# A change to a kernel

A Trainium2 kernel in Tile for eight cores. Each change is traced through the code before it is run; then its result is given, and at the end why.

## The inputs

From the reference program:

~~~python
kernel_name = 'mk_xattn_ffn_d1_seqx_r8_a5a2f4'
~~~

The reference program's inputs, by name, type and shape, before any split over the cores:

~~~text
x: bfloat16 [4, 256, 256]
ctx_512: bfloat16 [4, 512, 64]
L0_xattn_Wq: bfloat16 [256, 256]
L0_xattn_Wkv_expand: bfloat16 [512, 64]
L0_xattn_Wout: bfloat16 [256, 256]
L0_ffn_gate_w: bfloat16 [16, 256]
L0_ffn_w_gate: bfloat16 [16, 256, 176]
L0_ffn_w_up: bfloat16 [16, 256, 176]
L0_ffn_w_down: bfloat16 [16, 176, 256]
L0_ffn_sw_gate: bfloat16 [256, 352]
L0_ffn_sw_up: bfloat16 [256, 352]
L0_ffn_sw_down: bfloat16 [352, 256]
~~~

## The kernel

This version passes the check below.

~~~python
from contextlib import ExitStack
import ml_dtypes
import numpy as np
import concourse.bass as bass
from concourse import mybir
F32 = mybir.dt.float32
BF = mybir.dt.bfloat16
ALU = mybir.AluOpType
ACT = mybir.ActivationFunctionType
BIG = 3.0e38
E = mybir.EngineType
def input_shard_spec():
    b = (("core_a", "core_b"), None, None)
    return {"x": b, "ctx_512": b}
def _consts():
    bf = ml_dtypes.bfloat16
    p = np.arange(128)
    bundle = np.zeros((128, 8 + 256), np.float32)
    bundle[:, 0:8] = p[:, None] // 16 == np.arange(8)[None, :]
    for eg in range(2):
        for e in range(16):
            bundle[e, 8 + eg * 128:8 + (eg + 1) * 128] = 8 * eg + p // 16 == e
    mask = np.zeros((128, 2, 64), np.float32)
    for h in range(2):
        mask[:, h, :] = p[:, None] <= 2 * np.arange(64)[None, :] + h
    amat = np.zeros((128, 8, 8, 128), np.float32)
    for c in range(8):
        b, h = c // 2, c % 2
        for r in range(8):
            rb, rh = r // 2, r % 2
            if rb < b:
                amat[:, c, r, :] = 1.0
            elif rb == b:
                amat[:, c, r, :] = 2 * p[:, None] + rh < 2 * p[None, :] + h
    return np.eye(128).astype(bf), bundle.astype(bf), mask.astype(bf), amat.reshape(128, 8, 1024).astype(bf)
def kernel(tc, ins, outs):
    nc = tc.nc
    x, ctx = ins["x"], ins["ctx_512"]
    wq, wkv, wo = ins["L0_xattn_Wq"], ins["L0_xattn_Wkv_expand"], ins["L0_xattn_Wout"]
    gw, wg, wu, wd = ins["L0_ffn_gate_w"], ins["L0_ffn_w_gate"], ins["L0_ffn_w_up"], ins["L0_ffn_w_down"]
    sg, su, sd = ins["L0_ffn_sw_gate"], ins["L0_ffn_sw_up"], ins["L0_ffn_sw_down"]
    out = outs[0]
    c_i, c_b, c_mask, c_a = _consts()
    d_i = nc.inline_tensor(c_i, name="cident")
    d_b = nc.inline_tensor(c_b, name="cbundle")
    d_mask = nc.inline_tensor(c_mask, name="cmask")
    d_a = nc.inline_tensor(c_a, name="camat")
    with ExitStack() as es:
        cp = es.enter_context(tc.sbuf_pool(name="cst", bufs=1))
        lp = es.enter_context(tc.sbuf_pool(name="loop", bufs=2))
        psT = es.enter_context(tc.psum_pool(name="psT", bufs=2))
        psB = es.enter_context(tc.psum_pool(name="psB", bufs=4))
        psO = es.enter_context(tc.psum_pool(name="psO", bufs=1))
        es.enter_context(tc.manual_schedule(engines={E.PE, E.Activation, E.DVE, E.Pool, E.SP}))
        def sb(shape, dt, name):
            return cp.tile(shape, dt, name=name)
        def tr_bank():
            return psT.tile([128, 1024], BF, name="tr")
        def big():
            return psB.tile([128, 512], F32, name="big")
        x2 = sb([128, 2, 256], BF, "x2")
        nc.sync.dma_start(out=x2[:], in_=x[0].rearrange("(i two) c -> i two c", two=2))
        ident = sb([128, 128], BF, "ident")
        nc.scalar.dma_start(out=ident[:], in_=d_i[:, :])
        wq_s = sb([128, 2, 256], BF, "wq_s")
        nc.sync.dma_start(out=wq_s[:], in_=wq.rearrange("(t p) c -> p t c", p=128))
        wkv_s = sb([128, 4, 64], BF, "wkv_s")
        nc.scalar.dma_start(out=wkv_s[:], in_=wkv.rearrange("(t p) c -> p t c", p=128))
        ctx_s = sb([128, 2, 64], BF, "ctx_s")
        nc.sync.dma_start(out=ctx_s[:], in_=ctx[0, 0:256, :].rearrange("(t p) c -> p t c", p=128))
        bun = sb([128, 264], BF, "bun")
        nc.sync.dma_start(out=bun[:], in_=d_b[:, :])
        hm = bun[:, 0:8]
        mask2 = sb([128, 2, 64], BF, "mask2")
        nc.sync.dma_start(out=mask2[:], in_=d_mask[:, :, :])
        gw_s = sb([16, 256], BF, "gw_s")
        nc.sync.dma_start(out=gw_s[:], in_=gw[:, :])
        wo_s = sb([128, 2, 256], BF, "wo_s")
        nc.sync.dma_start(out=wo_s[:], in_=wo.rearrange("(t p) c -> p t c", p=128))
        sg_s = sb([128, 2, 384], BF, "sg_s")
        su_s = sb([128, 2, 384], BF, "su_s")
        wgr = sb([128, 16, 352], BF, "wgr")
        wur = sb([128, 16, 352], BF, "wur")
        wg_s = sb([128, 2, 16, 176], BF, "wg_s")
        wu_s = sb([128, 2, 16, 176], BF, "wu_s")
        wd_s = sb([128, 25, 256], BF, "wd_s")
        eps = sb([128, 1], F32, "eps")
        nc.gpsimd.memset(eps[:], 1e-5)
        nc.scalar.preload_act_table_set("natural_log_exp_and_others")
        hsel = nc.vector.partition_id() % 2
        for t in (sg_s, su_s):
            nc.gpsimd.memset(t[:, :, 352:384], 0.0)
        nc.gpsimd.memset(wd_s[96:128, 24, :], 0.0)
        nc.sync.dma_start(out=sg_s[:, :, 0:352], in_=sg.rearrange("(p k) i -> p k i", k=2))
        nc.sync.dma_start(out=su_s[:, :, 0:352], in_=su.rearrange("(p k) i -> p k i", k=2))
        for g in range(2):
            for w_r, w in ((wgr, wg), (wur, wu)):
                nc.sync.dma_start(out=w_r[:, 8 * g:8 * g + 8, :], in_=w[8 * g:8 * g + 8].rearrange("e (p k) i -> p e (k i)", k=2))
        pid = nc.sync.partition_id()
        amat = sb([128, 8, 128], BF, "amat")
        nc.sync.dma_start(out=amat[:].rearrange("p a b -> p (a b)"), in_=d_a[:, bass.ds(pid, 1), :].rearrange("p o c -> p (o c)"))
        nc.sync.dma_start(out=wd_s[:, 22:24, :], in_=sd[0:256, :].rearrange("(j p) c -> p j c", p=128))
        nc.sync.dma_start(out=wd_s[0:96, 24, :], in_=sd[256:352, :])
        def load_wd(g):
            nc.sync.dma_start(
                out=wd_s[:, 11 * g:11 * g + 11, :],
                in_=wd[8 * g:8 * g + 8].rearrange("l (m j) c -> (l m) j c", m=16))
        load_wd(0)
        vaug = sb([128, 2, 16, 17], BF, "vaug")
        nc.gpsimd.memset(vaug[:, :, :, 16:17], 1.0)
        pt1 = [sb([128, 8, 128], BF, f"pt1_{i}") for i in range(2)]
        for i in range(2):
            nc.gpsimd.memset(pt1[i][:, :, 0:64], 0.0)
        wpad = sb([128, 128], BF, "wpad")
        nc.gpsimd.memset(wpad[:], 0.0)
        ones = sb([128, 128], BF, "ones")
        nc.gpsimd.memset(ones[:], 1.0)
        ls = sb([128, 20], F32, "ls")
        nc.gpsimd.memset(ls[:, 16:20], -BIG)
        t8 = sb([128, 8], F32, "t8")
        nc.gpsimd.memset(t8[:, 4:8], -BIG)
        def relayout(eng, w_s, w_r, e0, e1):
            o = w_s[:, :, e0:e1, :].rearrange("p k e i -> p e k i")
            i = w_r[:, e0:e1, :].rearrange("p e (k i) -> p e k i", k=2)
            (eng.copy if eng is nc.scalar else eng.tensor_copy)(o, i)
        for w_s, w_r in ((wg_s, wgr), (wu_s, wur)):
            for e0 in (0, 4):
                relayout(nc.gpsimd, w_s, w_r, e0, e0 + 4)
        relayout(nc.gpsimd, wg_s, wgr, 8, 12)
        def rstd(var, nm):
            lv = sb([128, 1], F32, nm + "lv")
            nc.scalar.activation(lv[:], var, ACT.Ln, bias=eps[:])
            rs = sb([128, 1], F32, nm + "rs")
            nc.scalar.activation(rs[:], lv[:], ACT.Exp, scale=-0.5)
            return rs
        xd = x2[:, bass.ds(hsel, 1), :].rearrange("p o c -> p (o c)")
        st1 = sb([128, 6], F32, "st1")
        nc.vector.bn_stats(st1[:], xd)
        xs = sb([128, 256], BF, "xs")
        nc.vector.tensor_copy(xs[:], xd)
        mv1 = sb([128, 2], F32, "mv1")
        nc.vector.bn_aggr(mv1[:], st1[:])
        rs1 = rstd(mv1[:, 1:2], "l1")
        xc = sb([128, 256], BF, "xc")
        nc.vector.tensor_scalar(xc[:], xs[:], mv1[:, 0:1], None, ALU.subtract)
        tq = tr_bank()
        for ot in range(2):
            for kt in range(2):
                nc.tensor.transpose(tq[:, kt * 256 + ot * 128:kt * 256 + ot * 128 + 128], wq_s[:, ot, kt * 128:(kt + 1) * 128], ident[:])
        tk = tr_bank()
        for i, src in enumerate((wkv_s[:, 0, :], wkv_s[:, 1, :], ctx_s[:, 0, :], ctx_s[:, 1, :], wkv_s[:, 2, :], wkv_s[:, 3, :])):
            nc.tensor.transpose(tk[0:64, i * 128:(i + 1) * 128], src, ident[:])
        wqT = sb([128, 2, 256], BF, "wqT")
        nc.scalar.copy(wqT[:].rearrange("p a b -> p (a b)"), tq[:, 0:512])
        dg1 = sb([128, 128], BF, "dg1")
        nc.vector.tensor_scalar(dg1[:], ident[:], rs1[:], None, ALU.mult)
        kvT = sb([64, 768], BF, "kvT")
        nc.vector.tensor_copy(kvT[:, 0:512], tk[0:64, 0:512])
        ctxT = kvT[:, 256:512]
        th = big()
        for kt in range(2):
            nc.tensor.matmul(th[:, kt * 128:(kt + 1) * 128], xc[:, kt * 128:(kt + 1) * 128], dg1[:], start=True, stop=True)
        kps = big()
        for t in range(2):
            nc.tensor.matmul(kps[:, t * 256:(t + 1) * 256], kvT[:, t * 128:(t + 1) * 128], ctxT, start=True, stop=True)
        hlT = sb([128, 2, 128], BF, "hlT")
        nc.vector.tensor_copy(hlT[:].rearrange("p a b -> p (a b)"), th[:, 0:256])
        kT = sb([128, 2, 256], BF, "kT")
        nc.scalar.copy(kT[:].rearrange("p a b -> p (a b)"), kps[:])
        qps = big()
        for ot in range(2):
            for kt in range(2):
                nc.tensor.matmul(qps[:, ot * 128:(ot + 1) * 128], wqT[:, kt, ot * 128:(ot + 1) * 128], hlT[:, kt, :], start=(kt == 0), stop=(kt == 1))
        mask = sb([128, 64], BF, "mask")
        nc.vector.tensor_copy(mask[:], mask2[:, bass.ds(hsel, 1), :].rearrange("p o c -> p (o c)"))
        qT = sb([128, 2, 128], BF, "qT")
        qx = sb([128, 2, 8, 128], BF, "qx")
        def expand(t, q4):
            nc.vector.tensor_tensor(
                qx[:, t, 4 * q4:4 * q4 + 4, :], qT[:, t, :].unsqueeze(1).broadcast_to([128, 4, 128]),
                hm[:, 4 * q4:4 * q4 + 4].unsqueeze(2).broadcast_to([128, 4, 128]), ALU.mult)
        nc.vector.tensor_copy(qT[:].rearrange("p a b -> p (a b)"), qps[:, 0:256])
        nc.scalar.copy(kvT[:, 512:768], tk[0:64, 512:768])
        oT = psO.tile([128, 16, 17], F32, name="oT")
        at = sb([128, 16, 16], BF, "at")
        atf = at[:].rearrange("p a b -> p (a b)")
        ri = sb([128, 16], F32, "ri")
        atT = sb([128, 2, 128], BF, "atT")
        woTB = sb([128, 2, 272], BF, "woTB")
        gT = sb([128, 2, 16], BF, "gT")
        xT = sb([128, 2, 128], BF, "xT")
        gsb = sb([128, 16], F32, "gsb")
        y = psO.tile([128, 272], F32, name="y")
        mb = mask[:].unsqueeze(1)
        pt0 = [sb([128, 8, 128], BF, f"pt0_{t}") for t in range(2)]
        ta = None
        def score(t, c):
            s = big()
            if c < 2:
                nc.tensor.matmul(s[:], kT[:, t, 0:128], qx[:, t, 4 * c:4 * c + 4, :].rearrange("p a b -> p (a b)"), start=True, stop=True)
                nc.scalar.activation(pt0[t][:, 4 * c:4 * c + 4, :].rearrange("p a b -> p (a b)"), s[:], ACT.Exp, scale=0.25)
            else:
                s3 = s[:].rearrange("p (a b) -> p a b", a=8)
                nc.tensor.matmul(s3, kT[:, t, 128:256], qx[:, t, :, 64:128], start=True, stop=True)
                nc.scalar.activation(pt1[t][:, :, 64:128], s3, ACT.Exp, scale=0.25)
        def causal(t, c):
            if c < 2:
                d = pt0[t][:, 4 * c:4 * c + 4, 0:64]
                nc.vector.tensor_tensor(d, d, mb.broadcast_to([128, 4, 64]), ALU.mult)
            else:
                d = pt1[t][:, :, 64:128]
                nc.vector.tensor_tensor(d, d, mb.broadcast_to([128, 8, 64]), ALU.mult)
        def pv(t):
            for j in range(8):
                h = 8 * t + j
                nc.tensor.matmul(oT[:, h, :], pt0[t][:, j, :], vaug[:, 0, h, :], start=True, stop=False)
                nc.tensor.matmul(oT[:, h, :], pt1[t][:, j, :], vaug[:, 1, h, :], start=False, stop=True)
        def norm(t):
            hs = slice(8 * t, 8 * t + 8)
            nc.vector.reciprocal(ri[:, hs], oT[:, hs, 16])
            nc.vector.tensor_tensor(at[:, hs, :], oT[:, hs, 0:16], ri[:, hs].unsqueeze(2).broadcast_to([128, 8, 16]), ALU.mult)
        expand(0, 0)
        score(0, 0)
        expand(0, 1)
        score(0, 1)
        vps = big()
        for t in range(2):
            nc.tensor.matmul(vps[:, t * 256:(t + 1) * 256], ctxT[:, t * 128:(t + 1) * 128], kvT[:, 512:768], start=True, stop=True)
        nc.vector.tensor_copy(vaug[:, :, :, 0:16], vps[:].rearrange("p (t h d) -> p t h d", t=2, h=16))
        expand(1, 0)
        score(0, 2)
        causal(0, 0)
        expand(1, 1)
        causal(0, 1)
        score(1, 0)
        tw = tr_bank()
        for ot in range(2):
            for kt in range(2):
                nc.tensor.transpose(tw[:, kt * 256 + ot * 128:kt * 256 + ot * 128 + 128], wo_s[:, ot, kt * 128:(kt + 1) * 128], ident[:])
        causal(0, 2)
        score(1, 1)
        tg = tr_bank()
        for kt in range(2):
            nc.tensor.transpose(tg[:, kt * 16:(kt + 1) * 16], gw_s[:, kt * 128:(kt + 1) * 128], ident[0:16, 0:16])
        for kt in range(2):
            nc.tensor.transpose(tg[:, 256 + kt * 128:256 + (kt + 1) * 128], xs[:, kt * 128:(kt + 1) * 128], ident[:])
        nc.vector.tensor_copy(gT[:].rearrange("p a b -> p (a b)"), tg[:, 0:32])
        score(1, 2)
        pv(0)
        causal(1, 0)
        norm(0)
        causal(1, 1)
        nc.scalar.copy(woTB[:, :, 0:256], tw[:, 0:512].rearrange("p (a b) -> p a b", a=2))
        nc.scalar.copy(xT[:].rearrange("p a b -> p (a b)"), tg[:, 256:512])
        bps = big()
        for ot in range(2):
            for ct in range(2):
                nc.tensor.matmul(bps[:, ot * 16:ot * 16 + 16], wo_s[:, ct, ot * 128:(ot + 1) * 128], gT[:, ct, :], start=(ct == 0), stop=(ct == 1))
        for ct in range(2):
            nc.tensor.matmul(bps[:, 32:48], ones[:], gT[:, ct, :], start=(ct == 0), stop=(ct == 1))
        ta = tr_bank()
        nc.tensor.transpose(ta[:, 0:128], atf[:, 0:128], ident[:])
        causal(1, 2)
        pv(1)
        nc.scalar.copy(woTB[:, :, 256:272], bps[:, 0:32].rearrange("p (a b) -> p a b", a=2))
        nc.scalar.copy(gsb[:], bps[:, 32:48])
        nc.scalar.copy(atT[:, 0, :], ta[:, 0:128])
        nc.tensor.matmul(y[:, 0:256], ident[:], xs[:], start=True, stop=False, skip_group_check=True)
        for kt in range(2):
            nc.tensor.matmul(y[:, 256:272], xT[:, kt, :], gT[:, kt, :], start=False, stop=False, skip_group_check=True)
        norm(1)
        nc.tensor.matmul(y[:], atT[:, 0, :], woTB[:, 0, :], start=False, stop=False, skip_group_check=True)
        nc.tensor.transpose(ta[:, 128:256], atf[:, 128:256], ident[:])
        nc.vector.tensor_copy(atT[:, 1, :], ta[:, 128:256])
        nc.tensor.matmul(y[:], atT[:, 1, :], woTB[:, 1, :], start=False, stop=True, skip_group_check=True)
        st2 = sb([128, 6], F32, "st2")
        nc.vector.bn_stats(st2[:], y[:, 0:256])
        mv2 = sb([128, 2], F32, "mv2")
        nc.vector.bn_aggr(mv2[:], st2[:])
        rs2 = rstd(mv2[:, 1:2], "l2")
        yb = sb([128, 256], BF, "yb")
        nc.vector.tensor_scalar(yb[:], y[:, 0:256], mv2[:, 0:1], None, ALU.subtract)
        nm = sb([128, 1], F32, "nm")
        nc.vector.tensor_scalar(nm[:], mv2[:, 0:1], -1.0, None, ALU.mult)
        dg2 = sb([128, 128], BF, "dg2")
        nc.vector.tensor_scalar(dg2[:], ident[:], rs2[:], None, ALU.mult)
        nc.vector.scalar_tensor_tensor(ls[:, 0:16], gsb[:], nm[:], y[:, 256:272], ALU.mult, ALU.add)
        hp = big()
        for kt in range(2):
            nc.tensor.matmul(hp[:, kt * 128:(kt + 1) * 128], yb[:, kt:kt + 255:2], dg2[:], start=True, stop=True)
        hT = sb([128, 2, 128], BF, "hT")
        m8 = sb([128, 8], F32, "m8")
        nc.vector.max(m8[:], ls[:, 0:16])
        nc.vector.tensor_copy(hT[:, 0, :], hp[:, 0:128])
        nc.scalar.copy(hT[:, 1, :], hp[:, 128:256])
        nc.vector.tensor_copy(t8[:, 0:4], m8[:, 0:4])
        nmx = sb([128, 1], F32, "nmx")
        nc.vector.tensor_scalar(nmx[:], m8[:, 0:1], rs2[:], -1.0, ALU.mult, ALU.mult)
        rp = sb([128, 20], F32, "rp")
        nc.vector.match_replace(rp[:], t8[:], ls[:], BIG)
        mk = sb([128, 16], BF, "mk")
        nc.vector.tensor_scalar(mk[:], rp[:, 0:16], BIG, None, ALU.is_ge)
        mall = sb([128, 8, 16], BF, "mall")
        with tc.collective(replica_groups=[list(range(8))], shared_outs=[mall[:]], sems=1) as cc:
            (recv,) = cc.sems
            inc = cc.remote_dma_broadcast_einops(mall[:], mk[:], remote_sem=recv, repeat="R p f -> S p R f")
            cc.wait_inc(recv, inc, acquire=[mall[:]])
        nc.vector.memset(wd_s[0:1, 11, 0:1], 0.0)
        load_wd(1)
        e16 = sb([128, 16], F32, "e16")
        z = sb([128, 1], F32, "z")
        nc.scalar.activation(e16[:], ls[:, 0:16], ACT.Exp, bias=nmx[:], scale=rs2[:], accum_out=z[:])
        nc.scalar.preload_act_table(ACT.Silu)
        em = sb([128, 16], F32, "em")
        s4 = sb([128, 1], F32, "s4")
        nc.vector.scalar_tensor_tensor(em[:], e16[:], 1.0, mk[:], ALU.mult, ALU.mult, accum_out=s4[:])
        for e0 in (8, 10):
            relayout(nc.vector, wu_s, wur, e0, e0 + 2)
        dn = sb([128, 1], F32, "dn")
        nc.vector.scalar_tensor_tensor(dn[:], z[:], 1e-20, s4[:], ALU.mult, ALU.add)
        for e0 in (12, 14):
            relayout(nc.vector, wu_s, wur, e0, e0 + 2)
        rd = sb([128, 1], F32, "rd")
        nc.vector.reciprocal(rd[:], dn[:])
        for e0 in (12, 14):
            relayout(nc.vector, wg_s, wgr, e0, e0 + 2)
        emr = sb([128, 16], F32, "emr")
        nc.vector.tensor_scalar(emr[:], em[:], rd[:], None, ALU.mult)
        groups = [[22, 23, 24]] + [[g * 11 + i for i in ib] for g in range(2) for ib in ((0, 1, 2, 3), (4, 5, 6, 7), (8, 9, 10))]
        wx = sb([128, 2, 128], BF, "wx")
        mids = {}
        def lhs(ws, ss, t, kt):
            if t >= 22:
                return ss[:, kt, (t - 22) * 128:(t - 21) * 128]
            g, i = t // 11, t % 11
            return ws[:, kt].rearrange("p e i -> p (e i)")[:, g * 1408 + i:g * 1408 + i + 1398:11]
        def gate_up(gi):
            ts = groups[gi]
            n = len(ts)
            ps = []
            for ws, ss in ((wg_s, sg_s), (wu_s, su_s)):
                dst = big()
                for k, t in enumerate(ts):
                    for kt in range(2):
                        nc.tensor.matmul(dst[:, k * 128:(k + 1) * 128], lhs(ws, ss, t, kt), hT[:, kt, :], start=(kt == 0), stop=(kt == 1))
                ps.append(dst)
            return ps
        def wxb(gi):
            n = len(groups[gi])
            return wx[:, groups[gi][0] // 11, :].unsqueeze(1).broadcast_to([128, n, 128])
        def silu(gi, ps):
            n = len(groups[gi])
            sl = lp.tile([128, 512], BF, name="sil")
            nc.scalar.activation(sl[:, 0:n * 128], ps[0][:, 0:n * 128], ACT.Silu)
            return sl
        def mid_first(gi, ps):
            n = len(groups[gi])
            sl = silu(gi, ps)
            m = sb([128, 4, 128], BF, f"mid{gi}")
            nc.vector.tensor_tensor(m[:, 0:n, :].rearrange("p a b -> p (a b)"), sl[:, 0:n * 128], ps[1][:, 0:n * 128], ALU.mult)
            mids[gi] = m
        def mid_weight(gi):
            n = len(groups[gi])
            m2 = sb([128, 4, 128], BF, f"midw{gi}")
            nc.vector.tensor_tensor(m2[:, 0:n, :], mids[gi][:, 0:n, :], wxb(gi), ALU.mult)
            mids[gi] = m2
        def mid_late(gi, ps):
            n = len(groups[gi])
            uw = sb([128, 4, 128], BF, f"uw{gi}")
            nc.vector.tensor_tensor(uw[:, 0:n, :], ps[1][:, 0:n * 128].rearrange("p (a b) -> p a b", a=n), wxb(gi), ALU.mult)
            sl = silu(gi, ps)
            m = sb([128, 4, 128], BF, f"mid{gi}")
            nc.vector.tensor_tensor(m[:, 0:n, :].rearrange("p a b -> p (a b)"), sl[:, 0:n * 128], uw[:, 0:n, :].rearrange("p a b -> p (a b)"), ALU.mult)
            mids[gi] = m
        def down(gi, last=False):
            ts = groups[gi]
            for k, t in enumerate(ts):
                nc.tensor.matmul(y[:, 0:256], mids[gi][:, k, :], wd_s[:, t, :], start=False, stop=(last and k == len(ts) - 1), skip_group_check=True)
        for gi in range(4):
            mid_first(gi, gate_up(gi))
        down(0)
        rk = psO.tile([128, 16, 17], F32, name="oT")
        rkf = rk[:, 0, 0:16]
        for r in range(8):
            nc.tensor.matmul(rkf, amat[:, r, :], mall[:, r, :], start=(r == 0), stop=(r == 7))
        nc.vector.scalar_tensor_tensor(wpad[:, 0:16], rkf, 127.5, emr[:], ALU.is_lt, ALU.mult)
        p4 = gate_up(4)
        tw2 = tr_bank()
        nc.tensor.transpose(tw2[:, 0:128], wpad[:], ident[:])
        wT = sb([128, 128], BF, "wT")
        nc.vector.tensor_copy(wT[:], tw2[:, 0:128])
        wxp = psO.tile([128, 16, 17], F32, name="oT")
        wxf = wxp[:].rearrange("p a b -> p (a b)")
        for eg in range(2):
            nc.tensor.matmul(wxf[:, eg * 128:(eg + 1) * 128], bun[:, 8 + eg * 128:8 + (eg + 1) * 128], wT[:], start=True, stop=True)
        nc.vector.tensor_copy(wx[:].rearrange("p a b -> p (a b)"), wxf[:, 0:256])
        mid_late(4, p4)
        p5 = gate_up(5)
        mid_weight(1)
        down(1)
        mid_weight(2)
        mid_late(5, p5)
        p6 = gate_up(6)
        down(2)
        mid_weight(3)
        mid_late(6, p6)
        down(3)
        down(4)
        down(5)
        down(6, last=True)
        yo = sb([128, 256], BF, "yo")
        nc.vector.tensor_copy(yo[:, 0:128], y[:, 0:128])
        nc.scalar.copy(yo[:, 128:256], y[:, 128:256])
        yall = sb([128, 8, 256], BF, "yall")
        with tc.collective(replica_groups=[list(range(8))], shared_outs=[yall[:]], sems=1) as cc:
            (recv,) = cc.sems
            inc = cc.remote_dma_broadcast_einops(yall[:], yo[:], remote_sem=recv, repeat="R p f -> S p R f")
            cc.wait_inc(recv, inc, acquire=[yall[:]])
        nc.sync.dma_start(out=out.rearrange("b (i h) c -> i b h c", h=2), in_=yall[:].rearrange("i (b h) c -> i b h c", h=2))
~~~

## The check

Each version is built for the chip and then run in the instruction-level simulator with its race detector on. The run must end, and the outputs must be finite and agree with the reference within bounds. A version can fail by a data race, a semaphore race, a deadlock, NaN or inf, wrong values, a read of memory that it has not written, or a refusal by the build. The simulator fills memory that was never written with NaN and refuses most reads of bytes that still belong to an earlier tile. Tile gives a tile its slot at its first write; tiles of one tag take their slots in the order in which the code first writes them, while other ready work may be reordered; a deadlock over slots is found when the kernel is built.

## Change 1, to the kernel above

~~~diff
--- before.py
+++ after.py
@@ -1,3 +1,4 @@
+import math
 from contextlib import ExitStack
 import ml_dtypes
 import numpy as np
@@ -23,6 +24,9 @@
     mask = np.zeros((128, 2, 64), np.float32)
     for h in range(2):
         mask[:, h, :] = p[:, None] <= 2 * np.arange(64)[None, :] + h
+    bias = np.zeros((128, 2, 256), np.float32)
+    for h in range(2):
+        bias[:, h, :] = np.where(np.arange(256)[None, :] <= 2 * p[:, None] + h, 0.0, -BIG)
     amat = np.zeros((128, 8, 8, 128), np.float32)
     for c in range(8):
         b, h = c // 2, c % 2
@@ -32,7 +36,7 @@
                 amat[:, c, r, :] = 1.0
             elif rb == b:
                 amat[:, c, r, :] = 2 * p[:, None] + rh < 2 * p[None, :] + h
-    return np.eye(128).astype(bf), bundle.astype(bf), mask.astype(bf), amat.reshape(128, 8, 1024).astype(bf)
+    return np.eye(128).astype(bf), bundle.astype(bf), mask.astype(bf), bias.astype(bf), amat.reshape(128, 8, 1024).astype(bf)
 def kernel(tc, ins, outs):
     nc = tc.nc
     x, ctx = ins["x"], ins["ctx_512"]
@@ -40,10 +44,11 @@
     gw, wg, wu, wd = ins["L0_ffn_gate_w"], ins["L0_ffn_w_gate"], ins["L0_ffn_w_up"], ins["L0_ffn_w_down"]
     sg, su, sd = ins["L0_ffn_sw_gate"], ins["L0_ffn_sw_up"], ins["L0_ffn_sw_down"]
     out = outs[0]
-    c_i, c_b, c_mask, c_a = _consts()
+    c_i, c_b, c_mask, c_bias, c_a = _consts()
     d_i = nc.inline_tensor(c_i, name="cident")
     d_b = nc.inline_tensor(c_b, name="cbundle")
     d_mask = nc.inline_tensor(c_mask, name="cmask")
+    d_bias = nc.inline_tensor(c_bias, name="cbias")
     d_a = nc.inline_tensor(c_a, name="camat")
     with ExitStack() as es:
         cp = es.enter_context(tc.sbuf_pool(name="cst", bufs=1))
@@ -81,8 +86,8 @@
         su_s = sb([128, 2, 384], BF, "su_s")
         wgr = sb([128, 16, 352], BF, "wgr")
         wur = sb([128, 16, 352], BF, "wur")
-        wg_s = sb([128, 2, 16, 176], BF, "wg_s")
-        wu_s = sb([128, 2, 16, 176], BF, "wu_s")
+        wg_s = [sb([128, 2, 8, 176], BF, f"wg_s{g}") for g in range(2)]
+        wu_s = [sb([128, 2, 8, 176], BF, f"wu_s{g}") for g in range(2)]
         wd_s = sb([128, 25, 256], BF, "wd_s")
         eps = sb([128, 1], F32, "eps")
         nc.gpsimd.memset(eps[:], 1e-5)
@@ -106,6 +111,8 @@
                 out=wd_s[:, 11 * g:11 * g + 11, :],
                 in_=wd[8 * g:8 * g + 8].rearrange("l (m j) c -> (l m) j c", m=16))
         load_wd(0)
+        bias = sb([128, 256], BF, "bias")
+        nc.sync.dma_start(out=bias[:], in_=d_bias[:, bass.ds(pid % 2, 1), :].rearrange("p o c -> p (o c)"))
         vaug = sb([128, 2, 16, 17], BF, "vaug")
         nc.gpsimd.memset(vaug[:, :, :, 16:17], 1.0)
         pt1 = [sb([128, 8, 128], BF, f"pt1_{i}") for i in range(2)]
@@ -119,14 +126,19 @@
         nc.gpsimd.memset(ls[:, 16:20], -BIG)
         t8 = sb([128, 8], F32, "t8")
         nc.gpsimd.memset(t8[:, 4:8], -BIG)
-        def relayout(eng, w_s, w_r, e0, e1):
-            o = w_s[:, :, e0:e1, :].rearrange("p k e i -> p e k i")
-            i = w_r[:, e0:e1, :].rearrange("p e (k i) -> p e k i", k=2)
-            (eng.copy if eng is nc.scalar else eng.tensor_copy)(o, i)
+        hmx = sb([128, 8, 128], BF, "hmx")
+        nc.gpsimd.tensor_copy(hmx[:], hm.unsqueeze(2).broadcast_to([128, 8, 128]))
+        ebase = sb([128, 16], F32, "ebase")
+        nc.gpsimd.memset(ebase[:], math.e)
+        def relayout(eng, w_s, w_r, g, e0, e1):
+            eng.tensor_copy(
+                w_s[g][:, :, e0:e1, :].rearrange("p k e i -> p e k i"),
+                w_r[:, 8 * g + e0:8 * g + e1, :].rearrange("p e (k i) -> p e k i", k=2))
         for w_s, w_r in ((wg_s, wgr), (wu_s, wur)):
             for e0 in (0, 4):
-                relayout(nc.gpsimd, w_s, w_r, e0, e0 + 4)
-        relayout(nc.gpsimd, wg_s, wgr, 8, 12)
+                relayout(nc.gpsimd, w_s, w_r, 0, e0, e0 + 4)
+        for e0 in (0, 2, 4, 6):
+            relayout(nc.gpsimd, wg_s, wgr, 1, e0, e0 + 2)
         def rstd(var, nm):
             lv = sb([128, 1], F32, nm + "lv")
             nc.scalar.activation(lv[:], var, ACT.Ln, bias=eps[:])
@@ -148,39 +160,55 @@
             for kt in range(2):
                 nc.tensor.transpose(tq[:, kt * 256 + ot * 128:kt * 256 + ot * 128 + 128], wq_s[:, ot, kt * 128:(kt + 1) * 128], ident[:])
         tk = tr_bank()
-        for i, src in enumerate((wkv_s[:, 0, :], wkv_s[:, 1, :], ctx_s[:, 0, :], ctx_s[:, 1, :], wkv_s[:, 2, :], wkv_s[:, 3, :])):
+        def kv_tr(i, src):
             nc.tensor.transpose(tk[0:64, i * 128:(i + 1) * 128], src, ident[:])
+        kv_tr(0, wkv_s[:, 0, :])
+        kv_tr(1, wkv_s[:, 1, :])
         wqT = sb([128, 2, 256], BF, "wqT")
         nc.scalar.copy(wqT[:].rearrange("p a b -> p (a b)"), tq[:, 0:512])
         dg1 = sb([128, 128], BF, "dg1")
         nc.vector.tensor_scalar(dg1[:], ident[:], rs1[:], None, ALU.mult)
-        kvT = sb([64, 768], BF, "kvT")
-        nc.vector.tensor_copy(kvT[:, 0:512], tk[0:64, 0:512])
+        th = [big() for _ in range(2)]
+        for kt in range(2):
+            nc.tensor.matmul(th[kt][:, 0:128], xc[:, kt * 128:(kt + 1) * 128], dg1[:], start=True, stop=True)
+        kv_tr(2, ctx_s[:, 0, :])
+        kv_tr(3, ctx_s[:, 1, :])
+        hlT = [sb([128, 128], BF, f"hlT{kt}") for kt in range(2)]
+        nc.vector.tensor_copy(hlT[0][:], th[0][:, 0:128])
+        nc.scalar.copy(hlT[1][:], th[1][:, 0:128])
+        kvT = sb([64, 512], BF, "kvT")
+        nc.vector.tensor_copy(kvT[:], tk[0:64, 0:512])
         ctxT = kvT[:, 256:512]
-        th = big()
-        for kt in range(2):
-            nc.tensor.matmul(th[:, kt * 128:(kt + 1) * 128], xc[:, kt * 128:(kt + 1) * 128], dg1[:], start=True, stop=True)
-        kps = big()
+        tv = tr_bank()
+        for i in range(2):
+            nc.tensor.transpose(tv[0:64, i * 128:(i + 1) * 128], wkv_s[:, 2 + i, :], ident[:])
+        wvT = sb([64, 256], BF, "wvT")
+        nc.scalar.copy(wvT[:], tv[0:64, 0:256])
+        qps = [big() for _ in range(2)]
+        qT = [sb([128, 128], BF, f"qT{t}") for t in range(2)]
+        kT = [sb([128, 256], BF, f"kT{t}") for t in range(2)]
+        kps = [None, None]
+        def q_mm(t):
+            for kt in range(2):
+                nc.tensor.matmul(qps[t][:, 0:128], wqT[:, kt, t * 128:(t + 1) * 128], hlT[kt][:], start=(kt == 0), stop=(kt == 1))
+        def k_mm(t):
+            kps[t] = big()
+            nc.tensor.matmul(kps[t][:, 0:256], kvT[:, t * 128:(t + 1) * 128], ctxT, start=True, stop=True)
+        q_mm(0)
+        k_mm(0)
+        nc.vector.tensor_copy(qT[0][:], qps[0][:, 0:128])
+        nc.scalar.copy(kT[0][:], kps[0][:, 0:256])
+        q_mm(1)
+        k_mm(1)
+        vps = big()
         for t in range(2):
-            nc.tensor.matmul(kps[:, t * 256:(t + 1) * 256], kvT[:, t * 128:(t + 1) * 128], ctxT, start=True, stop=True)
-        hlT = sb([128, 2, 128], BF, "hlT")
-        nc.vector.tensor_copy(hlT[:].rearrange("p a b -> p (a b)"), th[:, 0:256])
-        kT = sb([128, 2, 256], BF, "kT")
-        nc.scalar.copy(kT[:].rearrange("p a b -> p (a b)"), kps[:])
-        qps = big()
-        for ot in range(2):
-            for kt in range(2):
-                nc.tensor.matmul(qps[:, ot * 128:(ot + 1) * 128], wqT[:, kt, ot * 128:(ot + 1) * 128], hlT[:, kt, :], start=(kt == 0), stop=(kt == 1))
+            nc.tensor.matmul(vps[:, t * 256:(t + 1) * 256], ctxT[:, t * 128:(t + 1) * 128], wvT[:], start=True, stop=True)
         mask = sb([128, 64], BF, "mask")
-        nc.vector.tensor_copy(mask[:], mask2[:, bass.ds(hsel, 1), :].rearrange("p o c -> p (o c)"))
-        qT = sb([128, 2, 128], BF, "qT")
         qx = sb([128, 2, 8, 128], BF, "qx")
         def expand(t, q4):
             nc.vector.tensor_tensor(
-                qx[:, t, 4 * q4:4 * q4 + 4, :], qT[:, t, :].unsqueeze(1).broadcast_to([128, 4, 128]),
-                hm[:, 4 * q4:4 * q4 + 4].unsqueeze(2).broadcast_to([128, 4, 128]), ALU.mult)
-        nc.vector.tensor_copy(qT[:].rearrange("p a b -> p (a b)"), qps[:, 0:256])
-        nc.scalar.copy(kvT[:, 512:768], tk[0:64, 512:768])
+                qx[:, t, 4 * q4:4 * q4 + 4, :], qT[t][:].unsqueeze(1).broadcast_to([128, 4, 128]),
+                hmx[:, 4 * q4:4 * q4 + 4, :], ALU.mult)
         oT = psO.tile([128, 16, 17], F32, name="oT")
         at = sb([128, 16, 16], BF, "at")
         atf = at[:].rearrange("p a b -> p (a b)")
@@ -197,11 +225,11 @@
         def score(t, c):
             s = big()
             if c < 2:
-                nc.tensor.matmul(s[:], kT[:, t, 0:128], qx[:, t, 4 * c:4 * c + 4, :].rearrange("p a b -> p (a b)"), start=True, stop=True)
+                nc.tensor.matmul(s[:], kT[t][:, 0:128], qx[:, t, 4 * c:4 * c + 4, :].rearrange("p a b -> p (a b)"), start=True, stop=True)
                 nc.scalar.activation(pt0[t][:, 4 * c:4 * c + 4, :].rearrange("p a b -> p (a b)"), s[:], ACT.Exp, scale=0.25)
             else:
                 s3 = s[:].rearrange("p (a b) -> p a b", a=8)
-                nc.tensor.matmul(s3, kT[:, t, 128:256], qx[:, t, :, 64:128], start=True, stop=True)
+                nc.tensor.matmul(s3, kT[t][:, 128:256], qx[:, t, :, 64:128], start=True, stop=True)
                 nc.scalar.activation(pt1[t][:, :, 64:128], s3, ACT.Exp, scale=0.25)
         def causal(t, c):
             if c < 2:
@@ -210,11 +238,10 @@
             else:
                 d = pt1[t][:, :, 64:128]
                 nc.vector.tensor_tensor(d, d, mb.broadcast_to([128, 8, 64]), ALU.mult)
-        def pv(t):
+        def pv(t, kb):
             for j in range(8):
                 h = 8 * t + j
-                nc.tensor.matmul(oT[:, h, :], pt0[t][:, j, :], vaug[:, 0, h, :], start=True, stop=False)
-                nc.tensor.matmul(oT[:, h, :], pt1[t][:, j, :], vaug[:, 1, h, :], start=False, stop=True)
+                nc.tensor.matmul(oT[:, h, :], (pt0, pt1)[kb][t][:, j, :], vaug[:, kb, h, :], start=(kb == 0), stop=(kb == 1), skip_group_check=True)
         def norm(t):
             hs = slice(8 * t, 8 * t + 8)
             nc.vector.reciprocal(ri[:, hs], oT[:, hs, 16])
@@ -223,31 +250,33 @@
         score(0, 0)
         expand(0, 1)
         score(0, 1)
-        vps = big()
-        for t in range(2):
-            nc.tensor.matmul(vps[:, t * 256:(t + 1) * 256], ctxT[:, t * 128:(t + 1) * 128], kvT[:, 512:768], start=True, stop=True)
-        nc.vector.tensor_copy(vaug[:, :, :, 0:16], vps[:].rearrange("p (t h d) -> p t h d", t=2, h=16))
+        nc.vector.tensor_copy(qT[1][:], qps[1][:, 0:128])
+        nc.vector.tensor_copy(mask[:], mask2[:, bass.ds(hsel, 1), :].rearrange("p o c -> p (o c)"))
+        nc.scalar.copy(kT[1][:], kps[1][:, 0:256])
+        score(0, 2)
         expand(1, 0)
-        score(0, 2)
         causal(0, 0)
         expand(1, 1)
         causal(0, 1)
         score(1, 0)
+        nc.scalar.copy(vaug[:, :, :, 0:16], vps[:].rearrange("p (t h d) -> p t h d", t=2, h=16))
+        causal(0, 2)
+        score(1, 1)
         tw = tr_bank()
         for ot in range(2):
             for kt in range(2):
                 nc.tensor.transpose(tw[:, kt * 256 + ot * 128:kt * 256 + ot * 128 + 128], wo_s[:, ot, kt * 128:(kt + 1) * 128], ident[:])
-        causal(0, 2)
-        score(1, 1)
+        causal(1, 0)
+        score(1, 2)
         tg = tr_bank()
         for kt in range(2):
             nc.tensor.transpose(tg[:, kt * 16:(kt + 1) * 16], gw_s[:, kt * 128:(kt + 1) * 128], ident[0:16, 0:16])
         for kt in range(2):
             nc.tensor.transpose(tg[:, 256 + kt * 128:256 + (kt + 1) * 128], xs[:, kt * 128:(kt + 1) * 128], ident[:])
+        pv(0, 0)
+        pv(0, 1)
+        nc.tensor.matmul(y[:, 0:256], ident[:], xs[:], start=True, stop=False, skip_group_check=True)
         nc.vector.tensor_copy(gT[:].rearrange("p a b -> p (a b)"), tg[:, 0:32])
-        score(1, 2)
-        pv(0)
-        causal(1, 0)
         norm(0)
         causal(1, 1)
         nc.scalar.copy(woTB[:, :, 0:256], tw[:, 0:512].rearrange("p (a b) -> p a b", a=2))
@@ -258,48 +287,100 @@
                 nc.tensor.matmul(bps[:, ot * 16:ot * 16 + 16], wo_s[:, ct, ot * 128:(ot + 1) * 128], gT[:, ct, :], start=(ct == 0), stop=(ct == 1))
         for ct in range(2):
             nc.tensor.matmul(bps[:, 32:48], ones[:], gT[:, ct, :], start=(ct == 0), stop=(ct == 1))
+        pv(1, 0)
         ta = tr_bank()
         nc.tensor.transpose(ta[:, 0:128], atf[:, 0:128], ident[:])
-        causal(1, 2)
-        pv(1)
         nc.scalar.copy(woTB[:, :, 256:272], bps[:, 0:32].rearrange("p (a b) -> p a b", a=2))
         nc.scalar.copy(gsb[:], bps[:, 32:48])
         nc.scalar.copy(atT[:, 0, :], ta[:, 0:128])
-        nc.tensor.matmul(y[:, 0:256], ident[:], xs[:], start=True, stop=False, skip_group_check=True)
-        for kt in range(2):
-            nc.tensor.matmul(y[:, 256:272], xT[:, kt, :], gT[:, kt, :], start=False, stop=False, skip_group_check=True)
+        causal(1, 2)
+        pv(1, 1)
         norm(1)
-        nc.tensor.matmul(y[:], atT[:, 0, :], woTB[:, 0, :], start=False, stop=False, skip_group_check=True)
-        nc.tensor.transpose(ta[:, 128:256], atf[:, 128:256], ident[:])
-        nc.vector.tensor_copy(atT[:, 1, :], ta[:, 128:256])
-        nc.tensor.matmul(y[:], atT[:, 1, :], woTB[:, 1, :], start=False, stop=True, skip_group_check=True)
-        st2 = sb([128, 6], F32, "st2")
-        nc.vector.bn_stats(st2[:], y[:, 0:256])
-        mv2 = sb([128, 2], F32, "mv2")
-        nc.vector.bn_aggr(mv2[:], st2[:])
-        rs2 = rstd(mv2[:, 1:2], "l2")
-        yb = sb([128, 256], BF, "yb")
-        nc.vector.tensor_scalar(yb[:], y[:, 0:256], mv2[:, 0:1], None, ALU.subtract)
-        nm = sb([128, 1], F32, "nm")
-        nc.vector.tensor_scalar(nm[:], mv2[:, 0:1], -1.0, None, ALU.mult)
-        dg2 = sb([128, 128], BF, "dg2")
-        nc.vector.tensor_scalar(dg2[:], ident[:], rs2[:], None, ALU.mult)
-        nc.vector.scalar_tensor_tensor(ls[:, 0:16], gsb[:], nm[:], y[:, 256:272], ALU.mult, ALU.add)
-        hp = big()
-        for kt in range(2):
-            nc.tensor.matmul(hp[:, kt * 128:(kt + 1) * 128], yb[:, kt:kt + 255:2], dg2[:], start=True, stop=True)
+        def start_y():
+            for kt in range(2):
+                nc.tensor.matmul(y[:, 256:272], xT[:, kt, :], gT[:, kt, :], start=False, stop=False, skip_group_check=True)
+            nc.tensor.matmul(y[:], atT[:, 0, :], woTB[:, 0, :], start=False, stop=False, skip_group_check=True)
+        flag = sb([1, 1], mybir.dt.int32, "flag")
+        ok = sb([128, 16], BF, "ok")
+        cnt = sb([128, 1], F32, "cnt")
+        cntb = sb([128, 1], BF, "cntb")
+        def check_sums():
+            nc.vector.tensor_scalar(ok[:], oT[:, :, 16], 1e-20, None, ALU.is_ge)
+            nc.vector.scalar_tensor_tensor(ok[:], oT[:, :, 16], 1e30, ok[:], ALU.is_le, ALU.mult, accum_out=cnt[:])
+            nc.vector.tensor_copy(cntb[:], cnt[:])
+        def check_flag():
+            fp = big()
+            nc.tensor.matmul(fp[0:1, 0:1], cntb[:], ones[:, 0:1], start=True, stop=True)
+            nc.vector.tensor_scalar(flag[:], fp[0:1, 0:1], 2047.5, None, ALU.is_lt)
         hT = sb([128, 2, 128], BF, "hT")
         m8 = sb([128, 8], F32, "m8")
-        nc.vector.max(m8[:], ls[:, 0:16])
-        nc.vector.tensor_copy(hT[:, 0, :], hp[:, 0:128])
-        nc.scalar.copy(hT[:, 1, :], hp[:, 128:256])
-        nc.vector.tensor_copy(t8[:, 0:4], m8[:, 0:4])
-        nmx = sb([128, 1], F32, "nmx")
-        nc.vector.tensor_scalar(nmx[:], m8[:, 0:1], rs2[:], -1.0, ALU.mult, ALU.mult)
+        aexp = sb([128, 16], F32, "aexp")
         rp = sb([128, 20], F32, "rp")
-        nc.vector.match_replace(rp[:], t8[:], ls[:], BIG)
         mk = sb([128, 16], BF, "mk")
-        nc.vector.tensor_scalar(mk[:], rp[:, 0:16], BIG, None, ALU.is_ge)
+        st2 = sb([128, 6], F32, "st2")
+        mv2 = sb([128, 2], F32, "mv2")
+        lv2 = sb([128, 1], F32, "lv2")
+        rs2 = sb([128, 1], F32, "rs2")
+        yb = sb([128, 256], BF, "yb")
+        nm = sb([128, 1], F32, "nm")
+        dg2 = sb([128, 128], BF, "dg2")
+        def finish_y(mid=None):
+            nc.tensor.transpose(ta[:, 128:256], atf[:, 128:256], ident[:])
+            nc.vector.tensor_copy(atT[:, 1, :], ta[:, 128:256])
+            nc.tensor.matmul(y[:], atT[:, 1, :], woTB[:, 1, :], start=False, stop=True, skip_group_check=True)
+            if mid is not None:
+                mid()
+            nc.vector.bn_stats(st2[:], y[:, 0:256])
+            nc.vector.bn_aggr(mv2[:], st2[:])
+            nc.scalar.activation(lv2[:], mv2[:, 1:2], ACT.Ln, bias=eps[:])
+            nc.scalar.activation(rs2[:], lv2[:], ACT.Exp, scale=-0.5)
+            nc.scalar.preload_act_table(ACT.Silu)
+            nc.vector.tensor_scalar(yb[:], y[:, 0:256], mv2[:, 0:1], None, ALU.subtract)
+            nc.vector.tensor_scalar(nm[:], mv2[:, 0:1], -1.0, None, ALU.mult)
+            nc.vector.tensor_scalar(dg2[:], ident[:], rs2[:], None, ALU.mult)
+            nc.vector.scalar_tensor_tensor(ls[:, 0:16], gsb[:], nm[:], y[:, 256:272], ALU.mult, ALU.add)
+            hp = big()
+            for kt in range(2):
+                nc.tensor.matmul(hp[:, kt * 128:(kt + 1) * 128], yb[:, kt:kt + 255:2], dg2[:], start=True, stop=True)
+            nc.vector.max(m8[:], ls[:, 0:16])
+            nc.vector.tensor_copy(hT[:].rearrange("p a b -> p (a b)"), hp[:, 0:256])
+            nc.vector.tensor_copy(t8[:, 0:4], m8[:, 0:4])
+            nc.vector.tensor_scalar(aexp[:], ls[:, 0:16], m8[:, 0:1], rs2[:], ALU.subtract, ALU.mult)
+            nc.vector.match_replace(rp[:], t8[:], ls[:], BIG)
+            nc.vector.tensor_scalar(mk[:], rp[:, 0:16], BIG, None, ALU.is_ge)
+        def exact_attention():
+            for h in range(16):
+                t, j = h // 8, h % 8
+                s = big()
+                nc.tensor.matmul(s[:, 0:256], ident[:], bias[:], start=True, stop=False)
+                nc.tensor.matmul(s[:, 0:256], qx[:, t, j, :], kT[t][:], start=False, stop=True)
+                mx = lp.tile([128, 1], F32, name="mx")
+                nc.vector.reduce_max(mx[:], s[:, 0:256], axis=mybir.AxisListType.X)
+                nx = lp.tile([128, 1], F32, name="nx")
+                nc.vector.tensor_scalar(nx[:], mx[:], -0.25, None, ALU.mult)
+                pr = lp.tile([128, 256], BF, name="pr")
+                nc.scalar.activation(pr[:], s[:, 0:256], ACT.Exp, bias=nx[:], scale=0.25)
+                tp = tr_bank()
+                for kb in range(2):
+                    nc.tensor.transpose(tp[:, kb * 128:(kb + 1) * 128], pr[:, kb * 128:(kb + 1) * 128], ident[:])
+                pT = lp.tile([128, 256], BF, name="pT")
+                nc.vector.tensor_copy(pT[:], tp[:, 0:256])
+                for kb in range(2):
+                    nc.tensor.matmul(oT[:, h, :], pT[:, kb * 128:(kb + 1) * 128], vaug[:, kb, h, :], start=(kb == 0), stop=(kb == 1))
+        start_y()
+        check_sums()
+        finish_y(check_flag)
+        unsafe = nc.values_load(flag[0:1, 0:1], engines=[E.PE, E.Activation, E.DVE], min_val=0, max_val=1)
+        with tc.If(unsafe > 0):
+            exact_attention()
+            norm(0)
+            norm(1)
+            ta = tr_bank()
+            nc.tensor.transpose(ta[:, 0:128], atf[:, 0:128], ident[:])
+            nc.vector.tensor_copy(atT[:, 0, :], ta[:, 0:128])
+            nc.tensor.matmul(y[:, 0:256], ident[:], xs[:], start=True, stop=False, skip_group_check=True)
+            start_y()
+            finish_y()
         mall = sb([128, 8, 16], BF, "mall")
         with tc.collective(replica_groups=[list(range(8))], shared_outs=[mall[:]], sems=1) as cc:
             (recv,) = cc.sems
@@ -308,24 +389,22 @@
         nc.vector.memset(wd_s[0:1, 11, 0:1], 0.0)
         load_wd(1)
         e16 = sb([128, 16], F32, "e16")
+        nc.gpsimd.tensor_tensor(e16[:], ebase[:], aexp[:], ALU.pow)
+        for e0 in (0, 2, 4, 6):
+            relayout(nc.gpsimd, wu_s, wur, 1, e0, e0 + 2)
         z = sb([128, 1], F32, "z")
-        nc.scalar.activation(e16[:], ls[:, 0:16], ACT.Exp, bias=nmx[:], scale=rs2[:], accum_out=z[:])
-        nc.scalar.preload_act_table(ACT.Silu)
+        ez = sb([128, 16], F32, "ez")
         em = sb([128, 16], F32, "em")
         s4 = sb([128, 1], F32, "s4")
-        nc.vector.scalar_tensor_tensor(em[:], e16[:], 1.0, mk[:], ALU.mult, ALU.mult, accum_out=s4[:])
-        for e0 in (8, 10):
-            relayout(nc.vector, wu_s, wur, e0, e0 + 2)
         dn = sb([128, 1], F32, "dn")
-        nc.vector.scalar_tensor_tensor(dn[:], z[:], 1e-20, s4[:], ALU.mult, ALU.add)
-        for e0 in (12, 14):
-            relayout(nc.vector, wu_s, wur, e0, e0 + 2)
         rd = sb([128, 1], F32, "rd")
-        nc.vector.reciprocal(rd[:], dn[:])
-        for e0 in (12, 14):
-            relayout(nc.vector, wg_s, wgr, e0, e0 + 2)
         emr = sb([128, 16], F32, "emr")
-        nc.vector.tensor_scalar(emr[:], em[:], rd[:], None, ALU.mult)
+        def weights():
+            nc.vector.scalar_tensor_tensor(em[:], e16[:], 1.0, mk[:], ALU.mult, ALU.mult, accum_out=s4[:])
+            nc.vector.scalar_tensor_tensor(ez[:], e16[:], 1e-20, e16[:], ALU.mult, ALU.min, accum_out=z[:])
+            nc.vector.tensor_tensor(dn[:], z[:], s4[:], ALU.add)
+            nc.vector.reciprocal(rd[:], dn[:])
+            nc.vector.tensor_scalar(emr[:], em[:], rd[:], None, ALU.mult)
         groups = [[22, 23, 24]] + [[g * 11 + i for i in ib] for g in range(2) for ib in ((0, 1, 2, 3), (4, 5, 6, 7), (8, 9, 10))]
         wx = sb([128, 2, 128], BF, "wx")
         mids = {}
@@ -333,7 +412,7 @@
             if t >= 22:
                 return ss[:, kt, (t - 22) * 128:(t - 21) * 128]
             g, i = t // 11, t % 11
-            return ws[:, kt].rearrange("p e i -> p (e i)")[:, g * 1408 + i:g * 1408 + i + 1398:11]
+            return ws[g][:, kt].rearrange("p e i -> p (e i)")[:, i:i + 1398:11]
         def gate_up(gi):
             ts = groups[gi]
             n = len(ts)
@@ -376,7 +455,9 @@
             ts = groups[gi]
             for k, t in enumerate(ts):
                 nc.tensor.matmul(y[:, 0:256], mids[gi][:, k, :], wd_s[:, t, :], start=False, stop=(last and k == len(ts) - 1), skip_group_check=True)
-        for gi in range(4):
+        mid_first(0, gate_up(0))
+        weights()
+        for gi in range(1, 4):
             mid_first(gi, gate_up(gi))
         down(0)
         rk = psO.tile([128, 16, 17], F32, name="oT")
@@ -409,8 +490,7 @@
         down(5)
         down(6, last=True)
         yo = sb([128, 256], BF, "yo")
-        nc.vector.tensor_copy(yo[:, 0:128], y[:, 0:128])
-        nc.scalar.copy(yo[:, 128:256], y[:, 128:256])
+        nc.scalar.copy(yo[:], y[:, 0:256])
         yall = sb([128, 8, 256], BF, "yall")
         with tc.collective(replica_groups=[list(range(8))], shared_outs=[yall[:]], sems=1) as cc:
             (recv,) = cc.sems
~~~

### Trace

1. The diff, hunk by hunk.
 - `_consts`: adds a `bias` constant [128,2,256], 0 or -BIG. One core's row is loaded on SP with `bass.ds(pid % 2, 1)`.
 - `wg_s`, `wu_s` become lists of two [128,2,8,176] tiles; `relayout` takes `g`; `lhs` indexes `ws[g]`.
 - Adds `hmx` [128,8,128] and `ebase` on Pool.
 - `th`, `hlT`, `qps`, `qT`, `kT`, `kps` are split per half; `wvT` gets its own transpose bank; tag "big" has 4 slots, tag "tr" has 2.
 - `pv(t)` becomes `pv(t, kb)` with `skip_group_check=True`; the order of scores, masks and copies changes.
 - The `y` start matmul moves earlier. `check_sums`, `check_flag` and `exact_attention` under `tc.If` are added.
 - Gate weights: Pool `pow`, `weights()`, `relayout` of `wu_s` on Pool.
 - Tail: one ACT copy of `y[:, 0:256]`.

2. Split weights. The old index was `g * 1408 + i`, and 8·176 = 1408. The new one is `i:i + 1398:11` in tile g: i=0 gives 0..1397, i=10 gives 10..1407, 128 elements each. Pool writes `wg_s[0]` and `wu_s[0]` (e0=0,4), `wg_s[1]` (0,2,4,6), and later `wu_s[1]` (0,2,4,6). All 16 experts are covered before groups 4 to 6 read them. Closed.

3. Slots of "big", by first write: th0, th1, qps0, kps0 fill the four. qps1 needs th0, freed by the `hlT[0]` copy. kps1 needs th1, freed by the ACT copy of `hlT[1]`. vps needs qps0, freed by the `qT[0]` copy. s00 needs kps0, freed by the ACT copy of `kT[0]`.
 At s01 the live tiles are qps1, kps1, vps and s00. Does s01 wait on something behind itself? DVE runs expand(0,0), expand(0,1), then the `qT[1]` copy, and none of them needs s01; ACT's exp of s00 also frees a slot. At s02, `kT[1]` is copied behind exp01 on ACT, which is reachable. At s10, vps is still live, and its reader `nc.scalar.copy(vaug...)` stands behind exp10 on ACT. A fixed rotation could make that a cycle, but slots come from a free pool and exp00 has already returned one. Closed on that allocation.

4. Slots of "tr": tq, tk, tv, tw, tg, ta. tv needs tq, freed by the `wqT` copy. tw needs tk (`kvT` copy), tg needs tv (`wvT` copy). ta needs tw, freed by the ACT copy into `woTB`, which follows score(1,2). No reader stands behind its waiter. PSUM banks are 2+4+2 = 8, unchanged. Closed.

5. First reads of new names. `hmx` is written by Pool from `bun` before `expand`. `wvT` is written by ACT before vps. `bias` is loaded by SP. `ebase` is a memset. `aexp` is written in `finish_y` before `pow`. `flag` is written by DVE in `check_flag`. Each has a writer. Pool's operands are all SBUF, so the no-PSUM rule is kept.

6. `pv`. Old code, per head: kb=0 with start, then kb=1 without, then the next head. New code:
 `pv(0, 0)` then `pv(0, 1)`, with `start=(kb == 0), stop=(kb == 1), skip_group_check=True`.
 `oT` is [128,16,17] F32 = 1088 bytes per partition, one bank. The Trainium skill's PSUM page states that a `first_mm` matmul clears the written bits of the whole 2 KiB bank on the quadrants it writes, and that a later matmul without it overwrites where the bit is clear.
 Trip j=0 of pv(0,0) starts head 0: all bits are cleared, then columns 0..16 are set. Trip j=1 starts head 1: the bits of columns 0..16 are cleared, then 17..33 are set. Middle trip j=4: only columns 68..84 are set. Last trip j=7: only columns 119..135 are set. The data of all eight heads remains.
 pv(0,1), j=0, start=False: the bits of columns 0..16 are clear, so the kb=1 product replaces the kb=0 sum. The same happens up to j=6. Only head 7 accumulates. pv(1,0) and pv(1,1) repeat this for heads 8..14. `skip_group_check` only silences the group check.

7. What do the overwritten heads hold? Is it only a wrong finite number? `nc.gpsimd.memset(pt1[i][:, :, 0:64], 0.0)` zeroes query columns 0..63, and scores fill only 64..127. The kb=1 product for queries 0..63 is therefore exactly 0 in all 17 columns, the sum column 16 included. `norm(0)` then does `nc.vector.reciprocal(ri[:, hs], oT[:, hs, 16])`, which is 1/0 = inf, and multiplies `oT[:, hs, 0:16]` = 0 by inf, which is NaN. `at`, `ta`, `atT` and then `y` carry it.

8. Does the fallback hide this? `check_sums` tests `oT[:, :, 16] >= 1e-20`; the zeros fail, the total stays below 2048, and `flag` is 1. `exact_attention` runs each head's two matmuls back to back, which accumulates correctly, and `norm`, `atT`, `y`, `ls`, `mk` are rewritten, `y` from a new start. The final outputs could therefore be right. The inf in `ri` and the NaN in `at` and `y` still arise before the branch, and the check counts non-finite values on the way.

9. The early `y` start clears only y's own bank, and the first later write to columns 256..271 finds clear bits, so it overwrites. This use is consistent with the same rule. It also shows that the fallback's restart of `y` relies on the bank-wide clear that breaks `pv`.

10. Other new operands. `check_sums` takes one PSUM tensor input and one SBUF. `cntb` holds counts up to 16, exact in bf16. `flag` compares 2048 with 2047.5. The Trainium skill does not say how Pool performs `pow`, nor how the branch is built for three engines; these stay open. The `ez` accumulation adds a term near 1e-20 of the sum, so an error there would be negligible.

11. Weighing. The bank-wide clear in `pv` is met first and on every schedule, because PE matmuls keep program order. Its first visible effect is the reciprocal of an exact zero. The forecast is inf, then NaN, on the way. What remains for a pass is a simulator that clears bits only over the written columns, or one that tolerates the NaN until the fallback repairs it.

Verdict before the run: it produces NaN or inf (chance of passing: 30 in 100).

### Result

The version produced NaN or inf.

~~~text
concourse.bass_interp.WorkerFailure: Worker process crashed during simulation: 1 (exit code 1), 2 (exit code 1), 3 (exit code 1), 4 (exit code 1), 5 (exit code 1), 6 (exit code 1), 7 (exit code 1), 8 (exit code 1)
Worker 1 raised bass_rust.NonfiniteError: ri_251 has 7168 nonfinite elements, 43.75%
(The other workers' errors are in this exception's `raised`, and on stderr.)
~~~

## Trying a fix

Steps 6 and 7 found this. In `norm(0)`, which reads `ri` broadcast to [128, 8, 16], 7 of 8 heads times 64 of 128 queries times 16 gives 7168 of 16384, the message's 43.75%. Starting only head 0 with `kb == 0` clears the bank once, so every later `kb=1` product accumulates.

~~~diff
--- before.py
+++ after.py
@@ -242,5 +242,5 @@
             for j in range(8):
                 h = 8 * t + j
-                nc.tensor.matmul(oT[:, h, :], (pt0, pt1)[kb][t][:, j, :], vaug[:, kb, h, :], start=(kb == 0), stop=(kb == 1), skip_group_check=True)
+                nc.tensor.matmul(oT[:, h, :], (pt0, pt1)[kb][t][:, j, :], vaug[:, kb, h, :], start=(kb == 0 and h == 0), stop=(kb == 1), skip_group_check=True)
         def norm(t):
             hs = slice(8 * t, 8 * t + 8)
~~~

Head 0 clears the bank; each other head's `kb=0` product finds clear bits in its own 17 columns and overwrites, then `kb=1` adds. The sums become positive and `flag` should be 0. `exact_attention` keeps adjacent pairs, so it needs no edit. The remaining risk lies in later code hidden until now: the branch and its join, Pool's `pow`, and the detector's view of them. These risks look moderate. Chance of passing: 85 in 100.

The patched version passed the check.

The pass confirms that one start for `oT` is enough in the simulator; the patched version was not run on a chip. The patch cures the fault and gives up no part of the change: `pv(1, 0)` and `pv(1, 1)` stay apart. It does not prove `exact_attention`: with sums inside the bounds of `check_sums`, `flag` is 0 and the arm is likely skipped. Its adjacent pairs need no mending for this fault.

## Why change 1 failed

The deciding rule is on the Trainium skill's PSUM page: `first_mm` clears the written bits, not the data, of the whole 2 KiB bank on its quadrants, and a later matmul without it overwrites where a bit is clear. The old `pv` ran a head's two matmuls back to back, so no other head's start came between them.

On a chip the same inf would arise, but the zero sums set `flag` and the fallback rewrites `oT`, `at` and `y` before anything is sent, so likely only the checker objects (not run).

The trace in hindsight. Steps 6 and 7 decided it and hold. The message names only `ri`, so it shows neither the NaN in `at` and `y` of step 7 nor the recovery in step 8. Its count fits seven heads of one `norm` call, read through the broadcast to [128, 8, 16], so the report comes in `norm(0)`, before the reciprocal of `norm(1)`. Step 3 rested on an assumption about slot allocation; the build, and the patched version's run to the end, settle that no deadlock arises. Of the doubts in step 10, the patched version settles for the simulator that `pow` is accepted and that the branch builds and the run gets past it. It does not show the fallback's arithmetic, since the arm is likely skipped.

To carry over. When accumulation pairs that share a PSUM bank are split into a pass of first halves and a pass of second halves, list which columns' written bits survive the last `start`. Let the first matmul of the first pass carry it, and let no other `start` reach that bank and quadrant while a pair there still waits for its second half; once every pair is complete, a new `start` is harmless to their sums.
